# A change to a kernel

A Trainium2 kernel in raw Bass. Each change is traced through the code before it is run; then its result is given, and at the end why.

## The inputs

The reference program's inputs, by name, type and shape:

~~~text
x: float32 [16, 56, 256]
ctx_2048: float32 [16, 1500, 256]
L0_attn_w_qkv: float32 [768, 256]
L0_attn_w_out: float32 [256, 256]
L0_attn_w_c1: float32 [64, 256]
L0_attn_w_c2: float32 [1, 64]
L0_xattn_wq: float32 [256, 256]
L0_xattn_bq: float32 [256]
L0_xattn_wkv: float32 [512, 256]
L0_xattn_bkv: float32 [512]
L0_xattn_wp: float32 [256, 256]
L0_xattn_bp: float32 [256]
L0_ffn_gate_w: float32 [256, 8]
L0_ffn_gate_b: float32 [8]
L0_ffn_w1: float32 [8, 256, 1024]
L0_ffn_b1: float32 [8, 1024]
L0_ffn_w2: float32 [8, 1024, 256]
L0_ffn_b2: float32 [8, 256]
~~~

## The kernel

This version passes the check below. Parts that the changes do not touch are left out, as marked.

~~~python
from contextlib import ExitStack
import math
import numpy as np
import concourse.bass as bass
from concourse import mybir
ALU = mybir.AluOpType
ACT = mybir.ActivationFunctionType
AX = mybir.AxisListType
F32 = mybir.dt.float32
F32R = mybir.dt.float32r
BF16 = mybir.dt.bfloat16
F16 = mybir.dt.float16
U32 = mybir.dt.uint32
I32 = mybir.dt.int32
B, S, D = 16, 56, 256
M = 1500
H, DH = 16, 16
E, F = 8, 1024
P = 128
CH = D // P
SP = 64
TILES = B * SP // P
# ... lines 23 to 29 stand in the diff
CHUNKS, MC = 3, 500
MT = 125
TPC = MC // MT
UNITS = 4 * CHUNKS
FT = F // P
A_STEPS = 15
GT = 2 * B * S // P + E - 1
REGION = B * S // P
XT = E * REGION + GT - 2 * B * S // P
DUMP = XT * P
ROUTE = 14
EARLY = 5
XW = D + 4
EPS = 1e-5
ROUND = 12582912.0
SHIFT = 4096.0
MASKED = -1e30
BANK_S = 0
BANK_T = 3
BANK_O = 5
BANK_KV = 6
XG_BANK, H_BANK = 0, 1
Y_BANKS = (6, 5)
BANK_A = 7
W_BANKS = ((BANK_S + 1, BANK_S + 2), (BANK_T, BANK_T + 1))
def decoder_layer(nc, x_tok, x_T, ctx_T, w_qkv_T, w_out_T, wq, bq_row, w_kv_T, bk_col, bv_row, wp, bp_row,
                  gate_w, gate_b_row, w1, b1, w2, b2, rope_cos, rope_sin, head_mask, pair_mask, causal, ident, iota_row, sel,
                  before, valid, dump, iota_tiles, out):
    with ExitStack() as ctx:
        def sb(name, shape, dt=F32):
            return ctx.enter_context(nc.sbuf_tensor(name, shape, dt))[:]
        def sem(name):
            return ctx.enter_context(nc.semaphore(name))
        ps = ctx.enter_context(nc.psum_tensor("ps", [P, 8, 512], F32))
        id32 = sb("id32", [P, P])
# ... lines 65 to 124 left out
        def sb(name, shape, dt=F32):
            return attention.enter_context(nc.sbuf_tensor(name, shape, dt))[:]
# ... lines 127 to 143 left out
        wkv_lo = sb("wkv_lo", [P, CH, 2 * D], F32R)
        ctx_raw = sb("ctx_raw", [P, 2, CH, MC])
        ctx_hi = sb("ctx_hi", [P, 2, CH, MC], F32R)
        ctx_lo = sb("ctx_lo", [P, 2, CH, MC], F32R)
        k_st = sb("k_st", [KA, 2, PAIRS, M + 4], F16)
        k_two = sb("k_two", [P, CH + 1, 2, MC], F16)
        q_st = sb("q_st", [KS, PAIRS, P], F16)
        v_sb = sb("v_sb", [P, 2, M // MT, H, VW])
        cos_sb = sb("cos_sb", [P, DH])
        sin_sb = sb("sin_sb", [P, 2, DH // 2])
        hmask = sb("hmask", [P, HG])
        causal_sb = sb("causal_sb", [P, SP])
        sel_sb = sb("sel_sb", [P, 32])
        bv_b = sb("bv_b", [P, D])
        bk_sb = sb("bk_sb", [P, CH])
# ... lines 159 to 165 stand in the diff
        a_pT = a_kbd[:, 0].rearrange("p c h s -> p (c h s)").rearrange("p (r n) -> p r n", r=PAIRS)
        qbd = sb("qbd", [KA, 2, PAIRS, 2, S], F16)
        pmask = sb("pmask", [KS, 2])
        a_q3 = a_s[:].rearrange("p h s -> p (h s)")[:, 0:PAIRS * KS].rearrange("p (r i d) -> p r i d", r=PAIRS, i=3)
        a_xq = sb("a_xq", [P, D], BF16)
        a_mx = sb("a_mx", [P, H])
        a_rs = sb("a_rs", [P, H])
        a_sum = sb("a_sum", [P, H])
        a_st = sb("a_st", [P, 6])
        a_mv = sb("a_mv", [P, 2])
        a_ve = sb("a_ve", [P, 1])
        a_pace = sb("a_pace", [P, 1])
        a_rstd = sb("a_rstd", [P, 1])
        a_am = sb("a_am", [P, 1])
        a_sx = sb("a_sx", [P, 1])
        a_rsx = sb("a_rsx", [P, 1])
        negmax = sb("negmax", [P, 1])
        neg_part = sb("neg_part", [P, CHUNKS])
        rsum = sb("rsum", [P, H])
        b_am = sb("b_am", [P, 1])
        b_s = sb("b_s", [P, 1])
        b_rs = sb("b_rs", [P, 1])
        b_st = sb("b_st", [P, 6])
        b_mv = sb("b_mv", [P, 2])
        b_ve = sb("b_ve", [P, 1])
        b_rstd = sb("b_rstd", [P, 1])
        b_pace = sb("b_pace", [P, 1])
        b_y = sb("b_y", [P, D])
        b_x2 = sb("b_x2", [P, D])
        b_q, b_oq = a_q1, a_xq
        b_x2T = a_t2[:, 0:D].rearrange("p (c n) -> p c n", c=CH)
        b_oqT = a_t2[:, D:D + P].bitcast(BF16).rearrange("p (c n) -> p c n", c=CH)
        staging = pT[:].rearrange("p a m n -> p (a m n)")
        wkv_raw = staging[:, 0:CH * 2 * D].rearrange("p (c n) -> p c n", c=CH)
        spare = v_sb[:, 1].rearrange("p m h d -> p (m h d)")
# ... lines 201 to 209 left out
        sb = whole
# ... lines 211 to 230 left out
        small_in = sem("small_in")
        w_nat_in = sem("w_nat_in")
        x_in = sem("x_in")
        ctx_in = [sem(f"ctx_in{k}") for k in range(2)]
        out_done = sem("out_done")
        set_dve = sem("set_dve")
        set_pe = sem("set_pe")
        set_act = sem("set_act")
        set_pool = sem("set_pool")
        ctx_hi_done = sem("ctx_hi_done")
        ctx_lo_done = sem("ctx_lo_done")
        unit_done = sem("unit_done")
        k_hi_done = sem("k_hi_done")
        unit_out = sem("unit_out")
        s_done = sem("s_done")
# ... lines 246 to 253 stand in the diff
        exp_done = sem("exp_done")
        pv_done = sem("pv_done")
        rsum_done = sem("rsum_done")
        o_read = sem("o_read")
        ones_in = sem("ones_in")
        ones_v = sem("ones_v")
        oT_done = sem("oT_done")
        o_back_done = sem("o_back_done")
        o_done = sem("o_done")
        k_out = [sem(f"k_out{g}") for g in range(CH)]
        k_in = [sem(f"k_in{i}") for i in range(CH + 1)]
        qbd_done = sem("qbd_done")
        a_qk_done = sem("a_qk_done")
        a_rope_mul = sem("a_rope_mul")
        a_rope = sem("a_rope")
# ... lines 269 to 367 left out
        k_dram = nc.dram_tensor("k_dram", (CH + 1, P, 2, MC), F16).ap()
# ... lines 369 to 385 left out
        def home(k, t):
            return BANK_S if t == 0 and k in (2, 4, 6) else BANK_A
# ... lines 388 to 391 left out
        def key_turn(b, c, g):
            n = CHUNKS * b + c
# ... lines 394 to 405 left out
        A_AT_DVE = {s: k for s, k in A_AT.items() if k not in (5, 6, 8)} | {7: 5}
# ... lines 407 to 409 left out
        def _(dve):
# ... lines 411 to 414 left out
            V.tensor_tensor(wkv_lo[:], wkv_raw, wkv_hi[:].bitcast(F32), ALU.subtract).then_inc(set_dve, 1)
            def weights_grid(n):
                a, shape = W_GRID[n], [P, CH, D]
                am, s, rs = w_am[:, :, n], w_s[:, :, n], w_rs[:, :, n]
                V.tensor_reduce(am, w_nat[n], AX.X, ALU.max, apply_absolute_value=True).then_inc(set_dve, 1)
# ... lines 420 to 425 left out
            def weights_int8(n):
# ... lines 427 to 430 left out
                V.tensor_scalar(w_int[n], w_t[n], ROUND + 127.0, ROUND, ALU.min, ALU.subtract).then_inc(set_dve, 1)
                for c in range(CH):
                    V.tensor_scalar(w_diag[n][:, c], id32[:], w_s[:, c, n:n + 1], None, ALU.mult).then_inc(set_dve, 1)
            def ctx_hi_step(b, j, c, first=False):
                k = (CHUNKS * j + c) % 2
                dve.wait_ge(ctx_in[k], 8 * (CHUNKS * b + c - k) + 16)
                if not first:
                    dve.wait_ge(unit_done, UNITS * b + C_FREE[c])
                V.tensor_copy(ctx_hi[:, k], ctx_raw[:, k]).then_inc(ctx_hi_done, 1)
            def unit_step(b, par, u):
                c, g = UNIT[u]
                if g in KEYS:
                    i = key_place(par, c, g)
                    dve.wait_ge(unit_done, UNITS * b + u + 1)
                    dve.wait_ge(k_hi_done, len(KEY_UNITS) * b + KEY_UNITS.index(u) + 1)
                    V.scalar_tensor_tensor(k_two[:, i, 1], ps[:, BANK_KV, 0:MC], bk_sb[:, g:g + 1], k_two[:, i, 0],
                                           ALU.add, ALU.subtract).then_inc(unit_out, 1)
            def max_step(b, p):
                n = PAIRS * b + p + 1
                dve.wait_ge(s_done, n)
                V.tensor_reduce(negmax[0:QW], ps[0:QW, BANK_S:BANK_S + CHUNKS, 0:MC], AX.XY, ALU.max,
                                negate=True).then_inc(max_done, 1)
            def max_by_bank(b, p):
                for c in range(CHUNKS):
                    dve.wait_ge(s_part, CHUNKS * (p - 1) + c + 1)
                    V.tensor_reduce(neg_part[0:QW, c:c + 1], ps[0:QW, BANK_S + c, 0:MC], AX.X, ALU.max,
                                    negate=True).then_inc(max_part, 1)
# ... lines 458 to 470 stand in the diff
                V.reciprocal(rsum[:].unsqueeze(2), o[:, :, DH:VW]).then_inc(rsum_done, 1)
                dve.wait_ge(rsum_done, t + 1)
                V.tensor_tensor(o_all[:, t].rearrange("p (h d) -> p h d", h=H), o[:, :, 0:DH],
                                rsum[:].unsqueeze(2).to_broadcast([P, H, DH]), ALU.mult).then_inc(o_read, 1)
                dve.wait_ge(o_read, t + 1)
                V.tensor_tensor(o_all[:, t], o_all[:, t], bv_b[:], ALU.add).then_inc(o_done, 1)
            def a_step(k, t):
                if k == 0:
                    dve.wait_ge(a_qk_done, t + 1)
                    qk = ps[:, BANK_A].rearrange("p (h d) -> p h d", d=DH)
                    V.tensor_tensor(a_t1.rearrange("p (h d) -> p h d", d=DH), qk,
                                    cos_sb[:].unsqueeze(1).to_broadcast([P, 2 * H, DH]), ALU.mult).then_inc(a_rope_mul, 1)
                    qk2 = ps[:, BANK_A].rearrange("p (h i e) -> p h i e", i=DH // 2, e=2)
                    t2 = a_t2.rearrange("p (h i e) -> p h i e", i=DH // 2, e=2)
                    for e in range(2):
# ... lines 486 to 494 left out
                elif k == 5:
                    dve.wait_ge(a_exp_done, t + 1)
                    V.tensor_reduce(a_sum[:], a_p.rearrange("p (h s) -> p h s", h=H), AX.X, ALU.add).then_inc(a_sum_done, 1)
# ... lines 498 to 502 left out
                elif k == 9:
# ... lines 504 to 515 left out
                    V.tensor_scalar(a_x1, a_y, a_mv[:, 0:1], a_rstd[:], ALU.subtract, ALU.mult).then_inc(a_x1_done, 1)
                elif k == 10:
                    dve.wait_ge(a_x1_done, t + 1)
                    V.tensor_reduce(a_am[:], a_x1, AX.X, ALU.max, apply_absolute_value=True).then_inc(a_quant, 1)
# ... lines 520 to 528 left out
                    V.tensor_scalar(a_xq[:], a_q1, ROUND, None, ALU.subtract).then_inc(a_xq_done, 1)
# ... lines 530 to 536 left out
                elif k in (13, 14):
                    h = k - 13
                    dve.wait_ge(a_qhi_done, 2 * t + h + 1)
                    low = q_st[2 * PD:KS, 4 * h:4 * h + 4]
                    V.tensor_tensor(low, ps[2 * PD:KS, BANK_A].rearrange("p (r n) -> p r n", r=4), low,
                                    ALU.subtract).then_inc(a_qlo_done, 1)
            def a_tail(k, t):
                if k == 4:
                    dve.wait_ge(a_masked, 2 * t + 2)
                    V.tensor_reduce(a_mx[:], a_s, AX.X, ALU.max).then_inc(a_max_done, 1)
                    dve.wait_ge(a_max_done, t + 1)
                    V.tensor_tensor(a_s, a_s, a_mx[:].unsqueeze(2).to_broadcast([P, H, SP]), ALU.subtract).then_inc(a_sub_done, 1)
            def first_shift(half):
                hs = slice(HG * half, HG * half + HG)
                dve.wait_ge(a_masked, half + 1)
                V.tensor_reduce(a_mx[:, hs], a_s[:, hs], AX.X, ALU.max).then_inc((h0_max, a_max_done)[half], 1)
                dve.wait_ge((h0_max, a_max_done)[half], 1)
                V.tensor_tensor(a_s[:, hs], a_s[:, hs], a_mx[:, hs].unsqueeze(2).to_broadcast([P, HG, SP]),
                                ALU.subtract).then_inc((h0_sub, a_sub_done)[half], 1)
            def first_division(half):
# ... lines 557 to 559 left out
                V.tensor_reduce(a_sum[:, hs], p, AX.X, ALU.add).then_inc((h0_sum, a_sum_done)[half], 1)
# ... lines 561 to 570 left out
            def b_step(k, t):
# ... lines 572 to 579 left out
                elif k == 6:
# ... lines 581 to 588 left out
                    V.tensor_tensor(r_gap[:], r_top[:, 1:2], r_top[:, 0:1], ALU.subtract).then_inc(route, 1)
# ... lines 590 to 597 left out
                elif k == 7:
# ... lines 599 to 605 left out
                    V.tensor_reduce(r_slot[:], r_prod[:], AX.X, ALU.add).then_inc(route, 1)
# ... lines 607 to 612 left out
            def b_tail(k, t):
                if k == 0:
                    dve.wait_ge(o_done, t + 1)
                    o = o_all[:, bass.ds(t, 1)].rearrange("p a n -> p (a n)")
                    V.tensor_reduce(b_am[:], o, AX.X, ALU.max, apply_absolute_value=True).then_inc(b_grid, 1)
# ... lines 618 to 623 left out
                elif k == 1:
                    dve.wait_ge(b_grid, 5 * t + 4)
                    V.tensor_scalar(b_q, b_q, ROUND - 127.0, ROUND + 127.0, ALU.max, ALU.min).then_inc(b_grid, 1)
                    dve.wait_ge(b_grid, 5 * t + 5)
                    V.tensor_scalar(b_oq[:], b_q, ROUND, None, ALU.subtract).then_inc(b_oq_done, 1)
                elif k == 2:
                    dve.wait_ge(b_sum, 3 * t + 1)
                    V.tensor_tensor(b_y, b_y, bp_b[:], ALU.add).then_inc(b_sum, 1)
                    dve.wait_ge(b_sum, 3 * t + 2)
                    V.tensor_tensor(b_y, b_y, x1_all[:, bass.ds(t, 1)].rearrange("p a n -> p (a n)"), ALU.add).then_inc(b_sum, 1)
                    dve.wait_ge(b_sum, 3 * t + 3)
                    V.bn_stats(b_st[:], b_y).then_inc(b_ln, 1)
                    dve.wait_ge(b_ln, 3 * t + 1)
                    V.memset(b_pace[:], 0.0)
                    V.bn_aggr(b_mv[:], b_st[:]).then_inc(b_ln, 1)
                    dve.wait_ge(b_ln, 3 * t + 2)
                    V.tensor_scalar(b_ve[:], b_mv[:, 1:2], EPS, None, ALU.add).then_inc(b_ln, 1)
                elif k == 3:
# ... lines 642 to 648 stand in the diff
                V.tensor_scalar(p_back[:, 2:3], p_back[:, 0:1], -1.0, float((TILES + 1) * P - 1), ALU.mult, ALU.add).then_inc(tail_set, 1)
                dve.wait_ge(tail_set, 3)
                V.tensor_scalar(rows_all[:, :, D], iota_t[:, 0:TILES], float(P), p_back[:, 1:2], ALU.mult, ALU.add).then_inc(tail_set, 1)
                V.tensor_copy(rows_all[:, :, D + 3], zeros[:, 0:TILES]).then_inc(tail_set, 1)
            n = [0]
            def own(ins):
                ins.then_inc(p_dve, 1)
                n[0] += 1
            def settle():
                dve.wait_ge(p_dve, n[0])
            def ends_of(counts):
                src = counts
                for i, step in enumerate((1, 2, 4)):
                    own(V.tensor_tensor(scan_e[:, i % 2, 4:], scan_e[:, src, 4:], scan_e[:, src, 4 - step:4 + E - step], ALU.add))
                    settle()
                    src = i % 2
                return scan_e[:, src, 4:]
            def early_counts():
# ... lines 667 to 669 left out
                own(V.tensor_scalar(scan_e[:, 2, 4:], n_full[:], ROUND, ROUND, ALU.add, ALU.subtract))
# ... lines 671 to 673 left out
            def early_table():
# ... lines 675 to 679 left out
                own(V.tensor_reduce(e_sum[:, few], e_cmp[:, few], AX.X, ALU.add))
# ... lines 681 to 683 left out
                own(V.tensor_reduce(t_done[:, few], e_done[:, few], AX.X, ALU.add))
                own(V.scalar_tensor_tensor(t_row[:, few], e_sum[:, few], float(REGION), iota_t[:, few], ALU.mult, ALU.add))
                settle()
                own(V.tensor_tensor(r_tab[:, few], t_row[:, few], t_done[:, few], ALU.subtract))
                at["early tiles known"] = n[0]
                own(V.tensor_tensor(shift[:], scan_e[:, 0, 4:], n_full[:], ALU.subtract))
# ... lines 690 to 693 left out
            def late_table():
# ... lines 695 to 699 left out
                own(V.tensor_scalar(n_late[:], n_late[:], ROUND, ROUND, ALU.add, ALU.subtract))
                settle()
                own(V.tensor_tensor(scan_e[:, 2, 4:], n_late[:], taken[:, 0:E], ALU.subtract))
                own(V.tensor_tensor(shift[:], taken[:, 1:E + 1], taken[:, 0:E], ALU.subtract))
                settle()
                own(V.tensor_tensor(n_late[:], shift[:], scan_e[:, 2, 4:], ALU.subtract))
# ... lines 706 to 709 left out
                own(V.tensor_reduce(e_sum[:, late], e_cmp[:], AX.X, ALU.add))
# ... lines 711 to 713 left out
                own(V.tensor_reduce(t_done[:, late], e_done[:], AX.X, ALU.add))
                own(V.scalar_tensor_tensor(t_row[:, late], e_sum[:, late], float(REGION), iota_t[:, few], ALU.mult, ALU.add))
                settle()
                own(V.scalar_tensor_tensor(r_tab[:, late], t_row[:, late], taken[:, 0:1], t_done[:, late], ALU.add, ALU.add))
                at["late tiles known"] = n[0]
            def batch(b, j, t, t_next, units_on, t_before):
                for slot in range(1, PAIRS + 1):
                    at_slot = PAIRS * j + slot
                    ak = A_AT_DVE.get(at_slot, -1)
                    bk = (B_SLOTS if t_next is not None else B_SLOTS_LAST).get(at_slot, -1)
                    bt = (B_TAILS if t_next is not None else B_TAILS_LAST).get(at_slot, -1)
                    bt_behind = (B_TAILS_BEHIND if t_next is not None else B_TAILS_BEHIND_LAST).get(at_slot, -1)
                    if slot < PAIRS or units_on:
                        b_of, p_of = (b, slot) if slot < PAIRS else (b + 1, 0)
                        if units_on:
                            max_step(b_of, p_of)
                        else:
# ... lines 731 to 737 stand in the diff
                        a_step(ak, t_next)
                    if slot == 2 and b == 0:
                        row_tails()
                    elif slot == 2 and j == 0:
                        o_step(t - 1)
                    if t_before is not None:
                        b_step(bk, t_before)
                        b_tail(bt, t_before)
                    if units_on:
                        for u in unit_slots(slot):
                            unit_step(b + 1, 1 - j, u)
                    if t_before is not None:
                        b_tail(bt_behind, t_before)
                    if slot == 1 and units_on:
                        ctx_hi_step(b + 1, 1 - j, 1)
                    elif slot == 3 and units_on:
                        ctx_hi_step(b + 1, 1 - j, 2)
                    elif slot == 7 and t_next is not None:
                        ctx_hi_step(b + 2, j, 0)
                    if t_next is not None:
                        a_tail(ak, t_next)
# ... lines 759 to 764 left out
            V.tensor_tensor(ctx_lo[:, 0], ctx_raw[:, 0], ctx_hi[:, 0].bitcast(F32), ALU.subtract).then_inc(ctx_lo_done, 1)
# ... lines 766 to 768 left out
            a_step(0, 0)
            dve.wait_ge(w_nat_in, 32)
            weights_grid(0)
            kbd_part(0)
            weights_int8(0)
            unit_step(0, 0, 2)
            a_step(3, 0)
            first_shift(0)
            a_step(4, 0)
            first_shift(1)
            first_division(0)
            first_division(1)
            ctx_hi_step(0, 0, 2)
            weights_grid(1)
            a_step(9, 0)
            unit_step(0, 0, 5)
# ... lines 785 to 791 stand in the diff
            dve.wait_ge(set_dve, W_SCALED)
            unit_step(0, 0, 6)
            a_step(12, 0)
            weights_int8(1)
            a_step(13, 0)
            unit_step(0, 0, 8)
# ... lines 798 to 804 stand in the diff
                batch(2 * it, 0, it, it + 1, True, it - 1)
                batch(2 * it + 1, 1, it, it + 1, True, it - 1)
            batch(B - 2, 0, TILES - 1, None, True, TILES - 2)
            batch(B - 1, 1, TILES - 1, None, False, TILES - 2)
            def xgT_step(g):
                dve.wait_ge(tx_done, g + 1)
                if g < 2:
                    dve.wait_ge(st_done, CHUNKS * PAIRS * (B - 1))
                V.tensor_copy(xgT[:, g % 2], ps[:, XG_BANK, 0:D].rearrange("p (c n) -> p c n", c=CH)).then_inc(xgT_done, 1)
            def gate(g):
                row, q = xg[:, g % 2], g % 4
                one = slice(q, q + 1)
                if g == EARLY:
                    dve.wait_ge(p_dve, at["late tiles known"])
                if g > EARLY:
                    dve.wait_ge(added, 16 * (g - 3))
# ... lines 821 to 872 left out
            def w2_lo_step(g):
                e = dve.value_load(e_tab[0:1, g:g + 1], min_val=0, max_val=E - 1)
                dve.wait_ge(w2_hi_done, g - EARLY + 1)
                V.tensor_tensor(w2_lo[:, g % 2], w2_sb[:, bass.ds(e, 1)].rearrange("p a f n -> p (a f) n"),
                                w2_hi[:, g % 2].bitcast(F32), ALU.subtract).then_inc(w2_lo_done, 1)
            def h_lo_step(g, fs=slice(0, FT), half=0):
                dve.wait_ge(h_hi_done, g - EARLY + 1 + half)
                V.tensor_tensor(h_lo[:, g % 2, fs], hT[:, g % 2, fs], h_hi[:, g % 2, fs].bitcast(F32),
                                ALU.subtract).then_inc(h_lo_done, 1)
# ... lines 882 to 885 left out
            def y_parts(k):
# ... lines 887 to 890 left out
                V.tensor_tensor(y_lo[:, k], y_sb[:, g % 2], y_hi[:, k].bitcast(F32), ALU.subtract).then_inc(y_lo_done, 1)
# ... lines 892 to 910 left out
            def normalise(q):
                dve.wait_ge(f_rstd, q + 1)
                for t in (2 * q, 2 * q + 1):
                    V.tensor_scalar(o_all[:, t], last_sum(t), mv8[:, t, 0:1], sm[:, 5, t:t + 1],
                                    ALU.subtract, ALU.mult).then_inc(f_out[q], 1)
# ... lines 916 to 931 left out
        def _(sp):
# ... lines 933 to 939 left out
            def load_ctx(b, j, c, first=False):
                if not first:
                    sp.wait_ge(ctx_lo_done, CHUNKS * b + c - 1)
                sp.dma_start(ctx_raw[:, (CHUNKS * j + c) % 2], ctx_T[bass.ds(b, 1), c].rearrange("a p c n -> (a p) c n")).then_inc(ctx_in[(CHUNKS * j + c) % 2], 16)
            def keys(b, par, u):
                c, g = UNIT[u]
                i = key_place(par, c, g)
                sp.wait_ge(unit_out, UNITS * b + u + 1)
                sp.dma_start(k_dram[i], k_two[:, i]).then_inc(k_out[g], 16)
                sp.wait_ge(k_out[g], 16 * (CHUNKS * b + c + 1))
                for r, part in enumerate((0, 1, 0)):
                    sp.dma_start(k_st[PD * r:PD * r + PD, par, 4 * g:4 * g + 4, MC * c:MC * c + MC],
                                 k_dram[i, :, part].rearrange("(r d) n -> d r n", r=4)).then_inc(k_in[i], 16)
            load_ctx(0, 0, 0, True)
            load_x(0, True)
            for dst, src in FOR_DEC:
                sp.dma_start(dst, src[:]).then_inc(dec_in, 16)
            for n, src in enumerate((wq, wp)):
                sp.dma_start(w_nat[n], src[:]).then_inc(w_nat_in, 16)
            load_ctx(0, 0, 1, True)
            for dst, src in SMALL:
# ... lines 961 to 967 stand in the diff
            load_ctx(1, 1, 0)
            keys(0, 0, 2)
            keys(0, 0, 5)
            keys(0, 0, 6)
            load_ctx(1, 1, 1)
            load_x(1)
            keys(0, 0, 8)
            load_ctx(1, 1, 2)
            keys(0, 0, 11)
            def clear(rows, done, it, q):
                sp.dma_start(rows[bass.ds(it, 1), :, 2 * q:2 * q + 2].rearrange("a p e n -> (a p) e n"),
                             zeros[:].unsqueeze(1).to_broadcast([P, 2, XW])).then_inc(done, 16)
            def keep_x2(t, kept):
                sp.wait_ge(b_x2_kept, kept)
                sp.dma_start(sums_tiles[bass.ds(t, 1)].rearrange("a p n -> (a p) n"),
# ... lines 983 to 1008 left out
            sp.wait_ge(ctx_lo_done, CHUNKS * B)
# ... lines 1010 to 1023 left out
            sp.wait_ge(st_done, CHUNKS * PAIRS * (B - 1))
# ... lines 1025 to 1048 left out
            for q in range(TILES // 2):
                two = slice(2 * q, 2 * q + 2)
                sp.wait_ge(f_out[q], 2)
                for j in range(2):
                    sp.dma_start(out_rows[j, :, two], o_all[SP * j:SP * j + S, two]).then_inc(out_done, 16)
            sp.wait_ge(out_done, 16 * TILES)
        @block.gpsimd
        def _(pool):
            nc.gpsimd.memset(ones[:], 1.0).then_inc(set_pool, 1)
            nc.gpsimd.memset(neg_half[:], -0.5).then_inc(set_pool, 1)
            nc.gpsimd.memset(a_vb[:], 0.0).then_inc(set_pool, 1)
            nc.gpsimd.memset(ones16[:], 1.0).then_inc(set_pool, 1)
            nc.gpsimd.memset(zeros[:], 0.0).then_inc(set_pool, 1)
            nc.gpsimd.memset(ohsum[:], 0.0).then_inc(set_pool, 1)
            nc.gpsimd.memset(euler[:], math.e).then_inc(set_pool, 1)
            nc.gpsimd.memset(taken[:, E:E + 1], 0.0).then_inc(set_pool, 1)
            nc.gpsimd.memset(scan_e[:, :, 0:4], 0.0).then_inc(set_pool, 1)
# ... lines 1066 to 1075 stand in the diff
                    pool.wait_ge(unit_done, UNITS * b + C_FREE[c])
                k = (CHUNKS * j + c) % 2
                pool.wait_ge(ctx_hi_done, CHUNKS * b + c + 1)
                for half in range(2):
                    for c2 in range(CH):
                        a = slice(MC // 2 * half, MC // 2 * half + MC // 2)
                        last = nc.gpsimd.tensor_tensor(ctx_lo[:, k, c2, a], ctx_raw[:, k, c2, a], ctx_hi[:, k, c2, a].bitcast(F32),
                                                       ALU.subtract)
                last.then_inc(ctx_lo_done, 1)
            def kbd_step(t, batches=(0, 1)):
                pool.wait_ge(a_qkT_done, t + 1)
                for g in range(CH):
                    for j in batches:
                        nc.gpsimd.tensor_tensor(
                            a_kbd[:, j, g],
# ... lines 1091 to 1098 left out
            def qbd_step(t, j, h, first=False):
                if j == 0:
                    pool.wait_ge(a_qlo_done, 2 * t + h + 1)
                if not first and h == 0:
                    pool.wait_ge(st_done, CHUNKS * PAIRS * (2 * t + j - 1))
                nc.gpsimd.tensor_tensor(
                    qbd[0:KS, j, 4 * h:4 * h + 4],
                    q_st[:, 4 * h:4 * h + 4, SP * j:SP * j + S].unsqueeze(2).to_broadcast([KS, 4, 2, S]),
                    pmask[:].unsqueeze(1).unsqueeze(3).to_broadcast([KS, 4, 2, S]), ALU.mult).then_inc(qbd_done, 1)
            ctx_lo_step(0, 0, 1, True)
            pool.wait_ge(dec_in, 16 * len(FOR_DEC))
            nc.gpsimd.tensor_copy(id16[:], id32[:]).then_inc(set_pool, 1)
            nc.gpsimd.tensor_copy(id_f16[:], id32[:, 0:QW]).then_inc(set_pool, 1)
            kbd_step(0, (1,))
            pool.wait_ge(small_in, 16 * len(SMALL))
            nc.gpsimd.tensor_copy(before16[:], before32).then_inc(set_pool, 1)
# ... lines 1115 to 1123 left out
            def iteration(it, t_before):
# ... lines 1125 to 1132 left out
                if t_before is not None:
# ... lines 1134 to 1187 left out
        def _(act):
# ... lines 1189 to 1195 left out
            def k_hi_step(b, u):
# ... lines 1197 to 1201 left out
                nc.scalar.activation(k_two[:, i, 0], ps[:, BANK_KV, 0:MC], ACT.Identity,
                                     bias=bk_sb[:, g:g + 1]).then_inc(k_hi_done, 1)
            def v_step(b, par, u):
                c, g = UNIT[u]
                m = TPC * c + 2 * (g - 2)
# ... lines 1207 to 1215 left out
            def row_step(b, par, p):
                act.wait_ge(row_done, PAIRS * b + p + 1)
                copy(qbd[KS:KA, par, p].rearrange("p h s -> p (h s)"),
                     ps[KS:KA, BANK_T + CHUNKS * p % 2, TPC * QW:TPC * QW + S].bitcast(F16)).then_inc(row_out, 1)
            def exp_step(b, p, g):
                n = CHUNKS * p + g
                act.wait_ge(st_done, CHUNKS * PAIRS * b + n + 1)
                nc.scalar.activation(pT[0:MT, (PAIRS * b + p) % 3, TPC * g:TPC * g + TPC],
                                     ps[0:MT, BANK_T + n % 2, 0:TPC * QW].rearrange("p (t n) -> p t n", t=TPC),
                                     ACT.Exp).then_inc(exp_done, 1)
            def oT_step(b, half):
                act.wait_ge(pv_done, PAIRS * b + 4 * half + 4)
                copy(oT_sb[:, b % 2, 4 * half:4 * half + 4], ps[:, BANK_O, 0:4 * QW].rearrange("p (c n) -> p c n", c=4)).then_inc(oT_done, 1)
            def a_step(k, t):
                if k == 1:
                    act.wait_ge(a_v_done, t + 1)
                    for j in range(2):
                        for hp in range(2):
                            src = ps[SP * j:SP * j + SP, BANK_A, 0:D].rearrange("p (r h d) -> p r h d", r=PAIRS, h=2)
                            copy(a_vb[SP * hp:SP * hp + SP, :, j, DH * hp:DH * hp + DH], src[:, :, hp]).then_inc(a_vb_done, 1)
                elif k == 2:
                    act.wait_ge(a_tqk_done, t + 1)
                    copy(a_qkT, ps[:, home(k, t)].rearrange("p (c n) -> p c n", c=4)).then_inc(a_qkT_done, 1)
                elif k == 4:
                    act.wait_ge(a_sub_done, t + 1)
                    nc.scalar.activation(a_p, a_p, ACT.Exp).then_inc(a_exp_done, 1)
                elif k in (5, 6):
                    act.wait_ge(a_tp_done, 2 * t + k - 4)
                    copy(a_pT[:, 4 * (k - 5):4 * (k - 5) + 4], ps[:, home(k, t)].rearrange("p (c n) -> p c n", c=4)).then_inc(a_pT_done, 1)
                elif k == 8:
                    act.wait_ge(a_to_done, t + 1)
                    copy(a_oT, ps[:, BANK_A, 0:D].rearrange("p (c n) -> p c n", c=CH)).then_inc(a_oT_done, 1)
                elif k == 9:
                    act.wait_ge(a_x1_done, t + 1)
                    copy(x1_all[:, bass.ds(t, 1)].rearrange("p a n -> p (a n)"), a_x1).then_inc(a_x1_kept, 1)
                elif k == 11:
                    act.wait_ge(a_txq_done, t + 1)
                    copy(a_xqT[:], ps[:, BANK_A].bitcast(BF16)[:, 0:D].rearrange("p (c n) -> p c n", c=CH)).then_inc(a_xqT_done, 1)
                elif k in (13, 14):
                    h = k - 13
                    act.wait_ge(a_tq_done, 2 * t + h + 1)
                    copy(q_st[:, 4 * h:4 * h + 4], ps[0:KS, BANK_A].rearrange("p (r n) -> p r n", r=4)).then_inc(a_qhi_done, 1)
# ... lines 1258 to 1270 left out
            def batch(b, j, t_next, units_on, t_before):
                for slot in range(1, PAIRS + 1):
                    p, even = slot - 1, slot % 2 == 0
                    us = unit_slots(slot) if units_on else []
                    row_step(b, j, p)
# ... lines 1276 to 1283 left out
                    if t_next is not None:
                        a_step(A_AT_ACT.get(PAIRS * j + slot, -1), t_next)
# ... lines 1286 to 1293 left out
                    if t_before is not None:
                        b_step((B_SLOTS if t_next is not None else B_SLOTS_LAST).get(PAIRS * j + slot, -1), t_before)
                    if even:
                        units(b + 1, 1 - j, us[1:])
            act.wait_ge(set_pool, 2)
# ... lines 1299 to 1301 left out
            for k in range(A_STEPS):
# ... lines 1303 to 1308 left out
                elif k == 9:
                    units(0, 0, us[:1])
                    a_step(k, 0)
                    units(0, 0, us[1:])
                else:
                    a_step(k, 0)
# ... lines 1315 to 1368 left out
                if g == GT - 1:
                    h_hi_step(g, slice(4, FT), 1)
                elif g >= EARLY:
                    h_hi_step(g)
            for q in (0, 2):
                act.wait_ge(f_mean, q // 2 + 1)
                act.wait_ge(f_rstd, q + 1)
                for t in (2 * q, 2 * q + 1):
                    nc.scalar.activation(o_all[:, t], last_sum(t), ACT.Identity, bias=sm[:, 6, t:t + 1]).then_inc(f_centre, 1)
                for t in (2 * q, 2 * q + 1):
                    act.wait_ge(f_centre, t + 1 - q)
                    nc.scalar.activation(o_all[:, t], o_all[:, t], ACT.Copy, scale=sm[:, 5, t:t + 1]).then_inc(f_out[q], 1)
        @block.tensor
        def _(pe):
            mm = nc.tensor.matmul
# ... lines 1384 to 1390 stand in the diff
                for g in range(CH):
                    for c in range(CH):
                        last = transpose(ps[:, W_BANKS[n][0]].bitcast(BF16)[:, c * D + g * P:c * D + g * P + P],
                                         w_int[n][:, g, c * P:c * P + P], P)
                last.then_inc(set_pe, 1)
                pe.wait_ge(set_dve, W_INT[n] + 4)
                if n == 1:
                    pe.wait_ge(b1_in, 16)
                    transpose(ps[:, W_BANKS[1][1], D:D + E * FT], b1_nat[:], E * FT)
                mm(ps[:, W_BANKS[n][1], 0:D], ones[:], w_diag[n].rearrange("p c n -> p (c n)"), start=True, stop=True).then_inc(set_pe, 1)
            SPLIT = ((0, 0), (0, 1), (1, 0))
            def unit(b, j, u, first=False):
                c, g = UNIT[u]
                place = (CHUNKS * j + c) % 2
                cs, ws = (ctx_hi, ctx_lo), (wkv_hi, wkv_lo)
                pe.wait_ge(ctx_lo_done, CHUNKS * b + c + 1)
                if not first:
                    pe.wait_ge(unit_out, UNITS * b + u)
                if g < 2:
                    for i, (x, w) in enumerate(SPLIT):
                        for k in range(CH):
                            last = mm(ps[:, BANK_KV, 0:MC], ws[w][:, k, P * g:P * g + P], cs[x][:, place, k, :],
# ... lines 1413 to 1421 left out
            def scores(b, j, p, first=False):
                if p == 0:
                    for i in (0, 2):
                        pe.wait_ge(k_in[i], 48 * ((CHUNKS * (b + 1) + 1 - i // 2) // 2))
                elif p == 4:
                    pe.wait_ge(k_in[1], 48 * CHUNKS * (b + 1))
                if p % 4 == 0:
                    pe.wait_ge(qbd_done, 2 * b + p // 4 + 1)
                if not first:
                    pe.wait_ge(max_done, PAIRS * b + p)
                for c in range(CHUNKS):
                    last = mm(ps[0:QW, BANK_S + c, 0:MC], qbd[0:KS, j, p].rearrange("p h s -> p (h s)"),
                              k_st[0:KS, j, p, MC * c:MC * c + MC], start=True, stop=True)
                last.then_inc(s_done, 1)
            def scores_by_bank(b, j, p):
                if p == 4:
                    pe.wait_ge(k_in[1], 48 * CHUNKS * (b + 1))
                    pe.wait_ge(qbd_done, 2 * b + 2)
                for c in range(CHUNKS):
                    if p == 1:
                        pe.wait_ge(max_done, PAIRS * b + 1)
                    else:
                        pe.wait_ge(max_part, CHUNKS * (p - 2) + c + 1)
# ... lines 1445 to 1454 stand in the diff
                if g == 0:
                    pe.wait_ge(row_out, PAIRS * b + p + 1)
                if isinstance(b, int) and b == 0 and n == 0:
                    pe.wait_ge(ones_in, 16)
                if not (isinstance(b, int) and b == 0 and n < 2):
                    pe.wait_ge(exp_done, CHUNKS * PAIRS * b + n - 1)
                for i in range(TPC):
                    a = MC * g + MT * i
                    last = mm(ps[:, BANK_T + n % 2, QW * i:QW * i + QW], k_st[:, j, p, a:a + P],
                              qbd[:, j, p].rearrange("p h s -> p (h s)"), start=True, stop=True)
                last.then_inc(st_done, 1)
            def pv(b, j, p):
                if p == 0:
                    pe.wait_ge(unit_out, UNITS * (b + 1))
                    if j == 1:
# ... lines 1470 to 1476 left out
                pe.wait_ge(exp_done, CHUNKS * (PAIRS * b + p + 1))
                for hp in range(2):
                    for m in range(M // MT):
                        i = m % TPC
                        last = mm(ps[32 * i:32 * i + VW, BANK_O, QW * (p % 4) + S * hp:QW * (p % 4) + S * hp + S],
                                  v_sb[0:MT, j, m, 2 * p + hp], pT[0:MT, (PAIRS * b + p) % 3, m, S * hp:S * hp + S],
                                  start=(m < TPC), stop=(m >= M // MT - TPC))
                last.then_inc(pv_done, 1)
            def o_back(t):
                pe.wait_ge(oT_done, 4 * t + 4)
                for h in range(H):
                    for j in range(2):
                        last = mm(ps[SP * j:SP * j + S, BANK_O, VW * h:VW * h + VW], oT_sb[:, j, h // 2, S * (h % 2):S * (h % 2) + S],
                                  sel_sb[:, 0:VW], start=True, stop=True)
                last.then_inc(o_back_done, 1)
            def a_step(k, t, first=False):
# ... lines 1493 to 1558 left out
                elif k in (13, 14):
# ... lines 1560 to 1564 left out
                    for r in range(4):
                        last = transpose(A[0:KS, P * r:P * r + P], a_q3[:, 4 * h + r].rearrange("p i d -> p (i d)"), P)
# ... lines 1567 to 1612 left out
            def batch(b, j, t_next, units_on, t_before):
                for slot in range(1, PAIRS + 1):
                    p, even = slot - 1, slot % 2 == 0
                    us = unit_slots(slot) if units_on else []
                    bk = (B_SLOTS if t_next is not None else B_SLOTS_LAST).get(PAIRS * j + slot, -1)
# ... lines 1618 to 1629 left out
                    if t_next is not None:
                        if t_before is not None:
                            b_over(2 if PAIRS * j + slot == 8 else B_SLOTS.get(PAIRS * j + slot - 1, -1), t_before)
                        a_step(A_AT.get(PAIRS * j + slot, -1), t_next)
# ... lines 1634 to 1637 left out
                    if even:
                        if t_before is not None:
                            b_step(bk, t_before, t_next is not None)
                        for u in us[1:]:
                            unit(b + 1, 1 - j, u)
                    else:
                        for u in us:
                            unit(b + 1, 1 - j, u)
                        for q in (p - 2, p - 1):
                            if q >= 0:
                                pv(b, j, q)
                            elif b > 0:
                                pv(b - 1, 1 - j, PAIRS + q)
                        if t_before is not None:
                            b_step(bk, t_before, t_next is not None)
                        if t_next is None and PAIRS * j + slot == 11:
                            mm(ps[:, BANK_KV, 0:E], ones16[:], oh16[:], start=True, stop=False)
# ... lines 1655 to 1661 stand in the diff
            unit(0, 0, 0, True)
            pe.wait_ge(dec_in, 16 * len(FOR_DEC))
            for k in range(A_STEPS):
                a_step(k, 0, True)
                if k == 5:
                    weights_step(0)
                for u in FIRST_UNITS.get(k, ()):
                    unit(0, 0, u)
            weights_step(1)
            unit(0, 0, 9)
            pe.wait_ge(set_act, 2)
            scores(0, 0, 0, True)
            unit(0, 0, 10)
            pe.wait_ge(set_act, 4)
            pe.wait_ge(b1_out, 1)
# ... lines 1677 to 1685 left out
            def tx(g):
                if g == 0:
                    pe.wait_ge(max_done, PAIRS * B)
# ... lines 1689 to 1800 left out
def dump_rows():
    row, tile, choice = np.ogrid[0:P, 0:TILES, 0:2]
    return np.where(row % SP < S, 0, DUMP + (choice * TILES + tile) * P + row).astype(np.float32)
def tables():
# ... lines 1805 to 1811 left out
    pair = (np.arange(KS)[:, None] % PD // DH == np.arange(2)[None, :]).astype(np.float32)
    causal = np.where(np.arange(SP)[None, :] <= (np.arange(P) % SP)[:, None], 0.0, MASKED).astype(np.float32)
    return {"rope_cos": cos, "rope_sin": np.ascontiguousarray(sin_pair), "head_mask": head, "pair_mask": pair, "causal": causal,
            "ident": np.eye(P, dtype=np.float32), "sel": np.tile(np.eye(32, dtype=np.float32), (P // 32, 1)),
            "before": np.triu(np.ones((P, P), np.float32), 1),
            "valid": (np.arange(P) % SP < S).astype(np.float32).reshape(P, 1), "dump": dump_rows(),
            "iota_tiles": np.ascontiguousarray(np.broadcast_to(np.arange(GT, dtype=np.float32), (P, GT))),
            "iota_row": np.ascontiguousarray(np.broadcast_to(np.arange(E, dtype=np.float32), (P, E)))}
def kernel(x, ctx_2048, L0_attn_w_qkv, L0_attn_w_out, L0_attn_w_c1, L0_attn_w_c2, L0_xattn_wq, L0_xattn_bq,
# ... lines 1821 to 1829 left out
    xp[:, :S] = np.asarray(x)
    xp = xp.reshape(TILES, P, D)
    ct = np.asarray(ctx_2048).reshape(B, CHUNKS, MC, CH, P).transpose(0, 1, 4, 3, 2)
# ... lines 1833 to 1848 left out
    out = nc.dram_tensor("out", (B, S, D), F32, kind="ExternalOutput").ap()
# ... lines 1850 to 1852 left out
~~~

## The check

Each version is built for the chip and then run in the instruction-level simulator with its race detector on. The run must end, and the outputs must be finite and agree with the reference within bounds. A version can fail by a data race, a semaphore race, a deadlock, NaN or inf, wrong values, a read of memory that it has not written, or a refusal by the build. The simulator fills memory that was never written with NaN and refuses most reads of bytes that still belong to an earlier tile.

## Change 1, to the kernel above

~~~diff
--- before.py
+++ after.py
@@ -23,7 +23,7 @@
 HG = P // DH
 PD = 2 * DH
 KS = 3 * PD
-KA = KS + 2
+KA = KS + 1
 PAIRS = H // 2
 QW = 2 * S
 VW = DH + 1
@@ -159,7 +159,7 @@
         pT = sb("pT", [P, 3, M // MT, QW])
         oT_sb = sb("oT_sb", [P, 2, PAIRS, QW])
         id_f16 = sb("id_f16", [P, QW], F16)
-        nm_row = sb("nm_row", [P, KA], F16)
+        nm_row = sb("nm_row", [P, KA + 1], F16)
         a_t2 = sb("a_t2", [P, 2 * D])
         a_p = a_s[:].rearrange("p h s -> p (h s)")
         a_q1 = sb("a_q1", [P, D])
@@ -246,8 +246,7 @@
         max_done = sem("max_done")
         s_part = sem("s_part")
         max_part = sem("max_part")
-        nm_hi_done = sem("nm_hi_done")
-        nm_lo_done = sem("nm_lo_done")
+        nm_done = sem("nm_done")
         row_done = sem("row_done")
         row_out = sem("row_out")
         st_done = sem("st_done")
@@ -458,13 +457,9 @@
                 dve.wait_ge(max_part, CHUNKS * p)
                 V.tensor_reduce(negmax[0:QW], neg_part[0:QW], AX.X, ALU.min).then_inc(max_done, 1)
                 dve.wait_ge(row_done, PAIRS * b + p)
-            def row_halves(b, p):
-                n = PAIRS * b + p + 1
-                dve.wait_ge(max_done, n)
-                V.tensor_scalar(nm_row[0:QW, KS:KS + 1], negmax[0:QW], 1.0 / SHIFT, None, ALU.mult).then_inc(nm_hi_done, 1)
-                dve.wait_ge(nm_hi_done, n)
-                V.tensor_scalar(nm_row[0:QW, KS + 1:KA], nm_row[0:QW, KS:KS + 1], SHIFT, negmax[0:QW],
-                                ALU.mult, ALU.subtract).then_inc(nm_lo_done, 1)
+            def row_step(b, p):
+                dve.wait_ge(max_done, PAIRS * b + p + 1)
+                V.tensor_scalar(nm_row[0:QW, KS:KA], negmax[0:QW], 1.0 / SHIFT, None, ALU.mult).then_inc(nm_done, 1)
             def o_step(t):
                 dve.wait_ge(o_back_done, t + 1)
                 o = ps[:, BANK_O, 0:H * VW].rearrange("p (h d) -> p h d", d=VW)
@@ -642,7 +637,7 @@
                     dve.wait_ge(b_rstd_done, t + 1)
                     V.tensor_scalar(b_x2, b_y, b_mv[:, 0:1], b_rstd[:], ALU.subtract, ALU.mult).then_inc(b_x2_done, 1)
             def row_tails():
-                dve.wait_ge(set_pool, 17)
+                dve.wait_ge(set_pool, 16)
                 V.tensor_reduce(p_back[:, 0:1], before16[:], AX.X, ALU.add).then_inc(tail_set, 1)
                 dve.wait_ge(tail_set, 1)
                 V.tensor_scalar(p_back[:, 1:2], p_back[:, 0:1], -1.0, float(P), ALU.mult, ALU.add).then_inc(tail_set, 1)
@@ -731,7 +726,7 @@
                             max_by_bank(b_of, p_of)
                         if ak == 13 and t_next is not None:
                             a_step(ak, t_next)
-                        row_halves(b_of, p_of)
+                        row_step(b_of, p_of)
                     if b == 0 and slot == 1:
                         unit_step(0, 0, 11)
                     if t_next is not None and ak != 13:
@@ -785,7 +780,7 @@
             a_step(10, 0)
             dve.wait_ge(small_in, 16 * len(SMALL))
             dve.wait_ge(set_act, 2)
-            dve.wait_ge(set_pool, 17)
+            dve.wait_ge(set_pool, 16)
             V.tensor_scalar(swq_b[:], swq_b[:], DH ** -0.5, None, ALU.mult).then_inc(set_dve, 1)
             V.tensor_scalar(bq_b[:], bq_b[:], DH ** -0.5, None, ALU.mult).then_inc(set_dve, 1)
             V.tensor_scalar(base8[:], iota8[:], float(REGION * P), None, ALU.mult).then_inc(set_dve, 1)
@@ -798,7 +793,7 @@
             a_step(14, 0)
             ctx_hi_step(1, 1, 0)
             max_step(0, 0)
-            row_halves(0, 0)
+            row_step(0, 0)
             batch(0, 0, 0, 1, True, None)
             batch(1, 1, 0, 1, True, None)
             for it in range(1, TILES - 1):
@@ -961,7 +956,7 @@
                 sp.dma_start(dst, src[:]).then_inc(small_in, 16)
             sp.dma_start(b1_nat[:], b1.rearrange("e (f p) -> (e f) p", p=P)).then_inc(b1_in, 16)
             load_ctx(0, 0, 2)
-            sp.wait_ge(set_pool, 13)
+            sp.wait_ge(set_pool, 12)
             sp.dma_start(k_st[KS:KA].rearrange("p a r n -> p (a r) n")[:, 1:, 0:M],
                          k_st[KS:KA, 0, 0:1, 0:M].to_broadcast([KA - KS, 2 * PAIRS - 1, M])).then_inc(ones_in, 16)
             keys(0, 0, 0)
@@ -1066,10 +1061,8 @@
             nc.gpsimd.memset(nm_row[:], 0.0).then_inc(set_pool, 1)
             nc.gpsimd.memset(k_st[:, :, :, M:M + 4], 0.0).then_inc(set_pool, 1)
             pool.wait_ge(set_pool, 11)
-            nc.gpsimd.memset(k_st[KS:KA, 0, 0, 0:M], -1.0).then_inc(set_pool, 1)
+            nc.gpsimd.memset(k_st[KS:KA, 0, 0, 0:M], SHIFT).then_inc(set_pool, 1)
             pool.wait_ge(set_pool, 12)
-            nc.gpsimd.memset(k_st[KS:KS + 1, 0, 0, 0:M], SHIFT).then_inc(set_pool, 1)
-            pool.wait_ge(set_pool, 13)
             nc.gpsimd.memset(v_sb[:, 0, :, :, DH:VW], 1.0).then_inc(set_pool, 1)
             def ctx_lo_step(b, j, c, first=False):
                 if not first:
@@ -1384,7 +1377,7 @@
             def transpose(dst, src, n):
                 return nc.tensor.transpose(dst, src, (id16 if src.dtype == BF16 else id32)[0:n, 0:n])
             def weights_step(n):
-                pe.wait_ge(set_pool, 16)
+                pe.wait_ge(set_pool, 15)
                 if n == 1:
                     pe.wait_ge(set_act, 2)
                 pe.wait_ge(set_dve, W_INT[n] + 2)
@@ -1445,10 +1438,10 @@
                     mm(ps[0:QW, BANK_S + c, 0:MC], qbd[0:KS, j, p].rearrange("p h s -> p (h s)"),
                        k_st[0:KS, j, p, MC * c:MC * c + MC], start=True, stop=True).then_inc(s_part, 1)
             def shift_row(b, p):
-                pe.wait_ge(nm_lo_done, PAIRS * b + p + 1)
+                pe.wait_ge(nm_done, PAIRS * b + p + 1)
                 if not (isinstance(b, int) and b == 0 and p == 0):
                     pe.wait_ge(exp_done, CHUNKS * (PAIRS * b + p) - 1)
-                nc.tensor.transpose(ps[0:KA, BANK_T + CHUNKS * p % 2, TPC * QW:TPC * QW + S].bitcast(F16), nm_row[0:QW],
+                nc.tensor.transpose(ps[0:KA, BANK_T + CHUNKS * p % 2, TPC * QW:TPC * QW + S].bitcast(F16), nm_row[0:QW, 0:KA],
                                     id_f16[0:QW]).then_inc(row_done, 1)
             def scores_T(b, j, p, g):
                 n = CHUNKS * p + g
@@ -1655,7 +1648,7 @@
                             mm(ps[:, BANK_KV, 0:E], ones16[:], ohsum[:], start=False, stop=True).then_inc(count_early, 1)
                     scores_T(b, j, p, 2)
             pe.wait_ge(set_dve, 2)
-            pe.wait_ge(set_pool, 14)
+            pe.wait_ge(set_pool, 13)
             for c in range(4):
                 last = mm(ps[:, BANK_O, QW * c:QW * c + QW], ones[:], ones[:, 0:QW], start=True, stop=True)
             last.then_inc(set_pe, 1)
~~~

### Trace

1. Hunks in order.
   - `KA = KS + 1` gives 97 instead of 98. It shapes `k_st`, `qbd`, and the slices `KS:KA` and `0:KA`.
   - `nm_row` becomes `[P, KA + 1]`, still 98 fp16 columns.
   - `nm_hi_done` and `nm_lo_done` are replaced by `nm_done`.
   - `row_halves` becomes `row_step` on Vector: one `tensor_scalar` into `nm_row[0:QW, KS:KA]`.
   - Two `set_pool` waits on Vector go from 17 to 16. The two `row_halves` calls are renamed.
   - The SP wait on `set_pool` goes from 13 to 12, before the DMA that replicates `k_st[KS:KA]`.
   - The two Pool memsets of -1.0 and SHIFT merge into one of SHIFT, and the wait at 13 is dropped.
   - The PE waits on `set_pool` go from 16 to 15 and from 14 to 13.
   - `shift_row` waits on `nm_done` and transposes `nm_row[0:QW, 0:KA]`.

2. What does the removed row do to the numbers? KS = 3*32 = 96. Formerly row 96 held hi = fp16(negmax/4096) against a key row of 4096. Row 97 held 4096*hi - negmax against -1. The sum was 4096*hi - (4096*hi - negmax) = negmax. Now only 4096*hi is added. fp16 has an 11-bit significand, so the shift is off by at most about negmax*2^-11. For a maximum of 40 that is about 0.02. In the subnormal range (|negmax| below 0.25) the spacing is 2^-24*4096, about 2.4e-4.

3. Does that offset reach the output? One column of `scores_T` is one query row of one head, and every key in that column receives the same 4096*hi. This holds because `k_st[96]` is 4096 at all M positions and `qbd[96]` is one value per column. `pT` is therefore scaled by one factor per query and head. `pv` multiplies `pT` by `v_sb[..., VW]`, whose last column is set, for side 0, by `memset(v_sb[:, 0, :, :, DH:VW], 1.0)`, so the sum carries the same factor. `V.reciprocal(..., o[:, :, DH:VW])` and the following `mult` divide it out. The exponent stays near or below 0, so Exp does not overflow. The precision loss cancels.

4. Counting `set_pool` as Pool issues it: `ones` 1, `neg_half` 2, `a_vb` 3, `ones16` 4, `zeros` 5, `ohsum` 6, `euler` 7, `taken` 8, `scan_e` 9, `nm_row` 10, `k_st` tail 11. After the wait at 11 the SHIFT memset makes 12. After the wait at 12 the `v_sb` memset makes 13. Then `id16` is 14, `id_f16` 15 and `before16` 16.
   - SP at 12 needs the SHIFT memset: met, and it is the twelfth of twelve.
   - PE at 13 covers all the memsets.
   - `weights_step` at 15 covers `id16` and `id_f16`.
   - `row_tails` and the setup at 16 cover `before16`, which `V.tensor_reduce(p_back..., before16[:])` reads.
   - `act.wait_ge(set_pool, 2)` still covers `ones` and `neg_half`.

   Each threshold on SP, PE and Vector moved by exactly one, with the increment that vanished. Lines 1115 to 1123 are left out, but the thresholds printed fit a total of 16.

5. Could any wait meet a different increment? All the printed `set_pool` increments come from Pool, and each threshold equals a prefix of that one stream. Between 12 and 13 the kept `pool.wait_ge(set_pool, 12)` stands, so 13 cannot arrive with the SHIFT write unfinished.

6. The replication DMA. Its destination is `k_st[96:97]` viewed as `[1, 16, 1504]`, cut to `[1, 15, 1500]`. Its source is `[1, 1, 1500]` broadcast to `[KA - KS, 2*PAIRS - 1, M] = [1, 15, 1500]`. The shapes agree. Dim 0 remains the partition with size 1, and the later steps stay within the row. A source may repeat, and the destination names each element once. The Trainium skill picks the engine count from the slowest non-size-1 dim, so 15 engines now instead of 2. HWDGE's sequencer supplies the remaining increments, so `ones_in` still ends at 16, which `pe.wait_ge(ones_in, 16)` needs. Source row 0 and destination rows 1 to 15 do not overlap.

7. Is every byte of row 96 written before `scores_T` reads it? Pair 0 of side 0 comes from the memset, the other fifteen from the DMA, and columns 1500 to 1503 from `memset(k_st[:, :, :, M:M + 4], 0.0)`. The last read is a = 1000 + 375 = 1375, up to 1503, inside 1504. The `keys` DMAs fill rows 0 to 95 only. No row 97 exists, and both matmul operands in `scores_T` take all 97 rows, so the contraction sizes match.

8. The transpose. Input is `nm_row[0:112, 0:97]` and the identity is 112 x 112. The output is `ps[0:97, bank, 448:504]` seen as 112 fp16 values. The 2-byte transpose rule asks for even runs starting on 4 bytes: 112 is even and column 448 starts at byte 1792. The odd 97 is the partition count, not the run length. Columns 0 to 95 were zeroed by the memset, and column 96 is written by `row_step`. 97 partitions touch the same four quadrants as 98, so the bits cleared are the same. Scalar then copies `ps[96:97]` to `qbd[96:97]`, starting at 96 on both sides, after `row_done`.

9. The new Vector instruction. `negmax[0:112]` is fp32 in SBUF; the output is one fp16 column in SBUF. Its read follows `dve.wait_ge(max_done, PAIRS * b + p + 1)`, signalled by the reduction that writes `negmax`. For the first pair the value is 1, for b = 1, p = 0 it is 9, for the last 128. One increment per call makes `nm_done` equal PAIRS*b + p + 1, exactly what `shift_row` waits for.

10. Did the removed `nm_hi_done` wait protect something else? It stood between the two halves, where the second read the first's output. With no second half, that dependence is gone. Its other effect was to make Vector finish an `a_step(13)` issued just before; that step's output goes to Pool through `a_qlo_done`, and `a_step(14)` uses other pairs of `q_st`. Nothing printed leaned on it.

11. Can the next pair's write overtake the transpose's read of `nm_row`? The new write sits where the former hi write sat. It follows `max_done`, hence `s_done` of the next pair, hence PE work queued before it; PE matmuls complete in program order per the Trainium skill. In the by-bank path `dve.wait_ge(row_done, PAIRS * b + p)` stands before `row_step`. The PE placement of `shift_row` against `scores` is in left-out lines 1618 to 1629. The next `negmax` reduction is behind `s_done`, or behind `max_part` in the by-bank path, and follows the reader in Vector's strict FIFO; the reader set only shrank.

12. Names: `row_step` on Vector lies in its own function scope beside Scalar's separate `row_step`. No printed line still uses `nm_hi_done`, `nm_lo_done` or `row_halves`.

13. Weighing: the numeric loss cancels in the division by the ones column, the semaphore counts shift consistently, and the shapes agree. The riskiest new access is the single-partition replication of `k_st[96:97]`, closed by `sp.wait_ge(set_pool, 12)` and `ones_in`. The remaining doubt is a left-out `set_pool` wait or a left-out use of `KA`. The forecast is a pass.

Verdict before the run: it passes the check (chance of passing: 90 in 100).

### Result

The version passed the check. It also gave the right result on a Trainium2 chip.

## Why change 1 passed

A near version failed with a data race:

~~~text
RaceCondition: Single-core race (core 0)
WRITE(neg_part) without proper synchronization with prior op READ(neg_part) which is DVE instruction #728, but this WRITE is only synchronized with DVE instructions through #727.
Prior Instruction I-1607 : DVE TensorReduce wait:S[row_done]>=121 out=[dt.float16@nm_row_set+96:[[98, 112], [1, 1]]] in=[dt.float32@neg_part_set:[[3, 112], [1, 3]]] op=AluOpType.min axis=AxisListType.X  update:S[max_done]++1
Current Instruction I-1612 : DVE TensorReduce wait:S[s_part]>=4 out=[dt.float32@neg_part_set:[[3, 112], [1, 1]]] in=[dt.float32@ps_set:[[4096, 112], [1, 500]]] op=AluOpType.max axis=AxisListType.X negate=True  update:S[max_part]++1
~~~

From that version to this one (the hunks that bear on the fault; 8 others are left out):

~~~diff
--- before.py
+++ after.py
@@ -454,6 +456,9 @@
                                     negate=True).then_inc(max_part, 1)
                 dve.wait_ge(max_part, CHUNKS * p)
+                V.tensor_reduce(negmax[0:QW], neg_part[0:QW], AX.X, ALU.min).then_inc(max_done, 1)
                 dve.wait_ge(row_done, PAIRS * b + p)
-                V.tensor_reduce(nm_row[0:QW, KS:KA], neg_part[0:QW], AX.X, ALU.min).then_inc(max_done, 1)
+            def row_step(b, p):
+                dve.wait_ge(max_done, PAIRS * b + p + 1)
+                V.tensor_scalar(nm_row[0:QW, KS:KA], negmax[0:QW], 1.0 / SHIFT, None, ALU.mult).then_inc(nm_done, 1)
             def o_step(t):
                 dve.wait_ge(o_back_done, t + 1)
@@ -720,7 +725,10 @@
                         else:
                             max_by_bank(b_of, p_of)
+                        if ak == 13 and t_next is not None:
+                            a_step(ak, t_next)
+                        row_step(b_of, p_of)
                     if b == 0 and slot == 1:
                         unit_step(0, 0, 11)
-                    if t_next is not None:
+                    if t_next is not None and ak != 13:
                         a_step(ak, t_next)
                     if slot == 2 and b == 0:
~~~

The place most easily broken is the reuse of `neg_part` in `max_by_bank`, run only in the last batch. For p = 1 the reduction reads `neg_part[0:QW]` and increments `max_done`. For p = 2 the first bank reduction overwrites column 0 after waiting only for `s_part` >= 3*(2-1)+0+1 = 4. That semaphore cannot stand in: `scores_by_bank` for p = 2, c = 0 waits for `max_part` >= 1, not for the reading reduction.

`row_step` keeps it right: `dve.wait_ge(max_done, PAIRS * b + p + 1)` asks for 122 at b = 15, p = 1, so Vector has seen the read complete before p = 2 begins.

The near version lacks that wait. Its message names `READ(neg_part)` by I-1607, which waits on `row_done` >= 121 = 8*15+1, and the write by I-1612, which waits on `s_part` >= 4. It says the write is synchronized only through #727 while the read is #728. The first printed hunk adds the wait in `row_step`, and the second calls it in every by-bank slot.

The passing kernel had the same protection in `row_halves`: `dve.wait_ge(max_done, n)`. The rule that Vector's issue order does not count as synchronization here comes from the message.

The trace in hindsight. The forecast was right. Step 9 quotes the deciding wait, but only for the read of `negmax`. Step 11 treats reuse of `nm_row` and `negmax`, and leans partly on "follows the reader in Vector's strict FIFO", which the message shows is not enough by itself; the `max_part` wait it also names is what serves `negmax` in the by-bank path. No step examines `neg_part`, whose protection is the one the near run shows missing. Steps 2 and 3, on the shift cancelling in the division, agree with the right values in the simulator and on the chip. Steps 4 and 11 touched left-out lines; the pass settles their doubts for this version under the check.

To carry over. When a change merges or removes steps that end in a same-engine wait, list every buffer whose reuse that wait orders, such as `neg_part` behind `max_done`, besides the operand of the next instruction.
